# A change to a kernel

A Trainium2 kernel in raw Bass. Each change is traced through the code before it is run; then its result is given, and at the end why.

## The inputs

The reference program's inputs, by name, type and shape:

~~~text
L0_attn_x: float32 [16, 256, 128]
L0_attn_w_q: float32 [128, 128]
L0_attn_w_k: float32 [128, 32]
L0_attn_w_v: float32 [128, 32]
L0_attn_w_o: float32 [128, 128]
L0_ffn_ln1_g: float32 [128]
L0_ffn_ln1_b: float32 [128]
L0_ffn_ln2_g: float32 [128]
L0_ffn_ln2_b: float32 [128]
L0_ffn_wq: float32 [128, 128]
L0_ffn_bq: float32 [128]
L0_ffn_wk: float32 [128, 128]
L0_ffn_bk: float32 [128]
L0_ffn_wv: float32 [128, 128]
L0_ffn_bv: float32 [128]
L0_ffn_wo: float32 [128, 128]
L0_ffn_bo: float32 [128]
L0_ffn_gate_w: float32 [128, 8]
L0_ffn_gate_b: float32 [8]
L0_ffn_w1: float32 [8, 128, 512]
L0_ffn_b1: float32 [8, 512]
L0_ffn_w2: float32 [8, 512, 128]
L0_ffn_b2: float32 [8, 128]
~~~

## The kernel

This version passes the check below. Parts that the changes do not touch are left out, as marked.

~~~python
from contextlib import ExitStack
import numpy as np
import concourse.bass as bass
from concourse import mybir
ALU = mybir.AluOpType
ACT = mybir.ActivationFunctionType
F32 = mybir.dt.float32
F16 = mybir.dt.float16
BF16 = mybir.dt.bfloat16
I32 = mybir.dt.int32
X = mybir.AxisListType.X
P = 128
B, S, D = 16, 256, 128
NH, NKV, HD = 16, 4, 8
# ... lines 15 to 27 left out
REGION = TOK + P
SLOTS = TOK // P + E - 1
IDLE = SLOTS - TOK // P
ROWS = E * REGION + IDLE * P
ROW = 264
PADS = 5
NCONST = dict(revexp=2 * E, base=E, ids=4, part=1, steps=E * (TOK // P), ends=E * (TOK // P), upto=E * E, slot=SLOTS * E,
              slotrow=SLOTS, half=HA, more=2 * T)
def constants():
    inv = 1.0 / np.float32(10000.0) ** (np.arange(0, HD, 2, dtype=np.float32) / np.float32(HD))
    at = np.arange(S, dtype=np.float32)[:, None] * inv[None, :].astype(np.float32)
    cos, sin = np.cos(at).astype(np.float32), np.sin(at).astype(np.float32)
# ... lines 40 to 46 left out
    small = dict(
# ... lines 48 to 52 left out
        ends=rows(np.tile(np.arange(TOK // P) * P + P - 1, (E, 1))),
        upto=rows(e[None, :] <= e[:, None]),
        slot=rows(np.repeat(np.arange(SLOTS), E)),
        slotrow=rows(np.arange(SLOTS) * P),
        half=rows(np.full(HA, -0.5)),
        more=rows([EPS] * T + [EPS * EPS / (1.0 + EPS)] * T),
    )
    small = np.concatenate([np.asarray(small[k], np.float32).reshape(P, n) for k, n in NCONST.items()], 1)
    q = np.arange(P)
    return dict(
        c_rope=np.ascontiguousarray(np.concatenate([spread(cos), spread(sin)], 1), np.float32),
        c_square=np.concatenate([np.eye(P), p < q[None, :], np.ones((P, P))], 1).astype(np.float32),
        c_small=np.ascontiguousarray(small),
        c_pick=np.where((q[:, None] < 3 * E) & (q[:, None] % E == np.arange(E * P // 2)[None, :] // (P // 2)), 0x3F803F80, 0
                        ).astype(np.uint32).view(np.float32),
    )
class Steps:
    def __init__(self, sem, names):
        self.sem, self.names = sem, names.split()
    def upto(self, n, name):
        return n * len(self.names) + self.names.index(name) + 1
class PlanSteps:
    def __init__(self, sem, names, after):
        self.sem = sem
        self.names = [names.split() + after.split() for _ in PLANS[:-1]] + [names.split()]
    def upto(self, k, name):
        return sum(len(names) for names in self.names[:k]) + self.names[k].index(name) + 1
def wait(eng, steps, n, name):
    if n >= 0:
        eng.wait_ge(steps.sem, steps.upto(n, name))
def wait_turn(eng, sem, n, buffers, each):
    eng.wait_ge(sem, (n // buffers + 1) * each)
EXPS = [(0, 2), (2, 1), (3, 2), (5, 1)]
RINGS = {'s': 2, 'p': 2}
RING_OF = dict(a="p", b="s", d_mx="s", d="p", e="s", p="p", g="p")
# ... lines 88 to 94 stand in the diff
LATE = dict(g_up="s")
ROOTS = 2
ONLY = dict(p_start=(0,), a_root=tuple(range(ROOTS)), a_pow=tuple(range(ROOTS, B)), p_bT=(0,), p_bTc=(0,), p_gain=(0,), p_scale=(0,), p_turn=(0,), p_bias=(0,), p_fold2=(0,), p_fold3=(0,), p_fold0=(0,), p_fold1=(0,), p_folds0=(0,), p_folds1=(0,), p_parts=(0,), p_rows=(0,), p_plan=tuple(last for last, *_ in PLANS), **{f"q_pad{e}": (PADDED,) for e in range(E)})
ORDER = {
    "a_add": (31, 104, 186, 264, 372, 528, 627, 765, 874, 995, 1139, 1261, 1405, 1498, 1691, 1828),
    "a_kT": (100, 158, 235, 370, 476, 614, 704, 811, 943, 1095, 1229, 1357, 1507, 1582, 1738, 1884),
    "a_kTc": (102, 161, 237, 377, 480, 619, 708, 817, 946, 1100, 1231, 1369, 1512, 1586, 1743, 1888),
    "a_load": (0, 2, 1, 3, 35, 214, 463, 661, 658, 852, 976, 1046, 1214, 1335, 1474, 1563),
    "a_pow": (175, 257, 366, 496, 626, 744, 888, 990, 1126, 1247, 1402, 1491, 1679, 1787),
    "a_qT": (99, 151, 223, 367, 450, 564, 680, 793, 927, 1072, 1179, 1327, 1495, 1580, 1735, 1858),
    "a_qTc": (101, 153, 229, 375, 455, 570, 688, 798, 930, 1079, 1197, 1333, 1505, 1589, 1740, 1877),
    "a_qkv": (24, 30, 162, 244, 352, 466, 599, 725, 844, 971, 1104, 1230, 1375, 1475, 1633, 1765),
    "a_red": (29, 38, 172, 252, 356, 486, 621, 738, 868, 982, 1121, 1244, 1398, 1484, 1664, 1784),
    "a_root": (32, 106),
    "a_rope": (28, 36, 182, 256, 362, 489, 613, 746, 859, 985, 1124, 1246, 1388, 1485, 1646, 1778),
    "a_split": (34, 120, 189, 288, 387, 533, 649, 774, 906, 1026, 1147, 1308, 1469, 1551, 1711, 1833),
    "a_sq": (26, 33, 169, 248, 355, 472, 610, 735, 853, 979, 1118, 1241, 1384, 1479, 1642, 1769),
    "a_stack": (37, 129, 206, 340, 394, 546, 656, 782, 916, 1057, 1165, 1315, 1477, 1561, 1723, 1843),
    "a_xT": (20, 25, 103, 185, 273, 404, 525, 694, 768, 889, 1036, 1156, 1305, 1413, 1566, 1696),
    "a_xTc": (21, 27, 154, 199, 275, 418, 538, 707, 776, 912, 1064, 1170, 1314, 1419, 1576, 1703),
    "b_exp0": (125, 187, 262, 413, 526, 659, 781, 897, 1015, 1150, 1285, 1411, 1565, 1627, 1794, 1976),
    "b_exp1": (131, 203, 278, 425, 545, 686, 787, 921, 1020, 1172, 1300, 1426, 1579, 1643, 1803, 1983),
    "b_exp2": (155, 226, 302, 444, 565, 693, 816, 941, 1066, 1192, 1316, 1442, 1590, 1722, 1870, 2018),
    "b_exp3": (166, 234, 315, 459, 584, 709, 828, 958, 1087, 1210, 1337, 1456, 1607, 1739, 1902, 2034),
    "b_mask0": (132, 200, 286, 419, 534, 666, 791, 903, 1021, 1155, 1291, 1431, 1581, 1637, 1806, 1992),
    "b_mask1": (152, 224, 291, 422, 553, 671, 795, 908, 1024, 1189, 1294, 1437, 1585, 1641, 1818, 1997),
    "b_mask2": (156, 228, 293, 430, 561, 691, 797, 931, 1042, 1194, 1306, 1441, 1592, 1675, 1820, 2004),
    "b_mask3": (163, 233, 326, 453, 572, 703, 832, 951, 1078, 1200, 1343, 1451, 1601, 1734, 1876, 2027),
    "b_mask4": (164, 238, 328, 465, 578, 705, 836, 954, 1083, 1205, 1349, 1455, 1606, 1737, 1885, 2039),
    "b_mask5": (170, 242, 331, 469, 593, 716, 841, 967, 1099, 1216, 1352, 1462, 1613, 1746, 1908, 2048),
    "b_sc0": (105, 165, 241, 383, 508, 631, 713, 830, 957, 1114, 1245, 1377, 1515, 1609, 1747, 1905),
    "b_sc1": (107, 173, 247, 391, 515, 646, 721, 840, 964, 1135, 1254, 1381, 1524, 1617, 1758, 1909),
    "b_sc2": (115, 179, 254, 406, 521, 651, 759, 914, 969, 1154, 1293, 1386, 1527, 1631, 1770, 1947),
    "b_sc3": (119, 180, 282, 432, 535, 669, 790, 923, 1044, 1178, 1303, 1391, 1533, 1644, 1780, 1994),
    "b_sc4": (124, 215, 287, 436, 554, 675, 799, 932, 1053, 1182, 1309, 1404, 1550, 1649, 1781, 2008),
# ... lines 130 to 178 left out
    "d_qkv0": (220, 332, 428, 581, 687, 815, 928, 1084, 1212, 1334, 1489, 1611, 1744, 1891, 2040, 2150),
    "d_qkv1": (230, 339, 462, 590, 715, 821, 937, 1096, 1215, 1338, 1511, 1622, 1750, 1897, 2045, 2156),
# ... lines 181 to 250 left out
    "g_y": (1615, 1671, 1786, 1846, 1865, 1910, 1946, 2070, 2073, 2155, 2189, 2209, 2261, 2281, 2314, 2332, 2344,
        2384, 2399, 2404, 2419, 2435, 2446, 2456, 2467, 2474, 2488, 2496, 2513, 2518, 2529, 2542, 2549, 2561, 2576,
        2583, 2588, 2598, 2600),
    "g_z": (1532, 1536, 1685, 1727, 1849, 1883, 1925, 1938, 2036, 2132, 2178, 2194, 2236, 2260, 2275, 2318, 2334,
        2364, 2390, 2397, 2410, 2413, 2432, 2441, 2454, 2463, 2477, 2486, 2498, 2510, 2521, 2531, 2538, 2551, 2564,
        2573, 2580, 2594, 2595),
    "p_bT": (297,),
    "p_bTc": (300,),
    "p_bias": (216,),
    "p_fold0": (157,),
    "p_fold1": (198,),
    "p_fold2": (202,),
    "p_fold3": (211,),
    "p_folds0": (159,),
    "p_folds1": (205,),
    "p_gain": (39,),
    "p_parts": (380,),
    "p_plan": (1371, 1948, 2302, 2376),
    "p_rows": (720,),
    "p_scale": (171,),
    "p_start": (240,),
    "p_turn": (208,),
    "q_pad0": (2185,),
    "q_pad1": (2192,),
    "q_pad2": (2197,),
    "q_pad3": (2205,),
    "q_pad4": (2211,),
    "q_pad5": (2217,),
    "q_pad6": (2223,),
    "q_pad7": (2228,),
    "w_fill": (4, 5, 6, 7, 8, 9, 10, 11, 12, 13, 14, 15, 16, 17, 18, 19, 22, 23, 40, 41, 42, 43, 44, 45, 46, 47, 48,
        49, 50, 51, 52, 53, 54, 55, 56, 57, 58, 59, 60, 61, 62, 63, 64, 65, 66, 67, 68, 69, 70, 71, 72, 73, 74, 75,
        76, 77, 78, 79, 80, 81, 82, 83, 84, 85, 86, 87, 88, 89, 90, 91, 92, 93, 94, 95, 96, 97, 98, 110, 111, 112,
        113, 114, 117, 118, 122, 123, 126, 127, 133, 134, 135, 136, 137, 138, 139, 140, 141, 142, 143, 144, 145, 146,
        147, 148, 149, 150, 190, 191, 192, 193, 194, 195, 196, 210, 267, 268, 269, 280, 281, 295, 303, 304, 305, 306,
        307, 308, 309, 316, 317, 318, 319, 320, 321, 322, 323, 324, 357, 358, 359, 360, 638, 668, 763, 1011, 1028,
        1029, 1030, 1031, 2276, 2277, 2278, 2279, 2339, 2353, 2354, 2355, 2372, 2373, 2374, 2491, 2558, 2590),
}
def ring_of(name, n):
    if name in LATE and n >= PLANS[-1][1]:
        return LATE[name]
    return RING_OF.get(name[:4]) or RING_OF[name[0]]
def plan_of(s):
    return next(k for k, (_, lo, hi) in enumerate(PLANS) if lo <= s < hi)
def batch_order():
    steps = [(rank, name, n) for name, ranks in ORDER.items()
             for n, rank in zip(ONLY.get(name, range(len(ranks))), ranks)]
    return [(name, n) for _, name, n in sorted(steps)]
def post_ln_block(nc, x, w_q, w_k, w_v, w_o, ln1_g, ln1_b, ln2_g, ln2_b, wq, bq, wk, bk, wv, bv, wo, bo,
                  gate_w, gate_b, w1, b1, w2, b2, c_rope, c_square, c_small, c_pick, out):
    with ExitStack() as ctx:
        def sb(name, shape, dt=F32):
            return ctx.enter_context(nc.sbuf_tensor(name, shape, dt))
        def psum(name, shape, dt=F32):
            return ctx.enter_context(nc.psum_tensor(name, shape, dt))
        def sem(name):
            return ctx.enter_context(nc.semaphore(name))
        def steps(name, names):
            return Steps(sem(name), names)
        routed = nc.dram_tensor("routed_rows", (ROWS, ROW), F32).ap()
        ring = {k: [psum(f"ring_{k}{j}", [P, 1024 if k == "s" else 512]) for j in range(count)]
                for k, count in RINGS.items()}
        out1 = psum("out1", [P, 512])
        out2 = psum("out2", [P, 512])
        ident = sb("ident", [P, 3 * P])
        identh = sb("identh", [P, P], F16)
        blank = sb("blank", [P, 512], F16)
        rope = sb("rope", [P, 2, T * HD])
        small = sb("small", [P, sum(NCONST.values())])
        w_qkv1 = sb("w_qkv1", [P, D + 2 * NKV * HD])
        w_raw = sb("w_raw", [P, D])
        w_out1 = sb("w_out1", [P, D])
        w_qkv2 = sb("w_qkv2", [P, 3 * D])
        w_out2 = sb("w_out2", [P, D])
        b_qkv2 = sb("b_qkv2", [P, 3 * D])
        b_out2 = sb("b_out2", [P, D])
        ln_cols = sb("ln_cols", [P, 4])
        gain2 = sb("gain2", [P, 1])
# ... lines 329 to 353 left out
        v1 = sb("v1", [P, 2, T, NKV, 2, 32])
# ... lines 355 to 430 left out
        eye, before, ones = (ident[:, j * P:(j + 1) * P] for j in range(3))
# ... lines 432 to 438 left out
        s_p = steps("s_p", "blank v1 v1a v1b v2 k2 v2a v2b ms up down")
        a_t = steps("a_t", "xT qkv")
# ... lines 441 to 457 left out
        c_p = steps("c_p", "more rstd x1")
        gain_s = steps("gain_s", "gain b1 b2 w1 w2 bv")
        fold_t = steps("fold_t", "x0 x1 x2 x3")
        fold_v = steps("fold_v", "b1 b2 w1 w2 bo")
        row_p = steps("row_p", "row")
        MAXES = " ".join(f"max{j}" for j in range(8))
        d_t = steps("d_t", "xT qkv0 qkv1")
        d_w = steps("d_w", "v0 v1")
# ... lines 466 to 469 left out
        d_v = steps("d_v", "qkv0 qkv1 hi lo")
# ... lines 471 to 493 left out
        rstd_p = steps("rstd_p", "ve x")
        y_out = [sem(f"y_out{j}") for j in range(4)]
        x_d = x.rearrange("b s d -> (b s) d")
        out_d = out.rearrange("b s d -> (b s) d")
        w1_d = w1.rearrange("e d f -> (e d) f")
        def spread_row(v):
            return v.rearrange("(a d) -> a d", a=1).broadcast_to([P, v.shape[0]])
        def halves(v):
            return v.rearrange("p (c v) (z y) -> p c (v z) y", v=2, y=16)[:, :, 0::3, 0:HD]
        QKV1 = [
            (rope[:].rearrange("p a b -> p (a b)"), c_rope), (w_qkv1[:, D:D + 32], w_k), (w_qkv1[:, D + 32:D + 64], w_v),
        ]
        CONSTS = [(ident[:, P:], c_square[:, P:]), (small[:], c_small)]
        WEIGHTS = [
            (w_out1[:], w_o), (w_qkv2[:, 0:D], wq), (w_qkv2[:, D:2 * D], wk), (w_qkv2[:, 2 * D:3 * D], wv),
            (w_out2[:], wo),
        ]
        BIASES = [
            *[(ln_cols[:, j:j + 1], v.rearrange("(d a) -> d a", a=1)) for j, v in enumerate((ln1_g, ln1_b, ln2_g, ln2_b))],
            (b_qkv2[:, 0:D], spread_row(bq)), (b_qkv2[:, D:2 * D], spread_row(bk)), (b_qkv2[:, 2 * D:3 * D], spread_row(bv)),
            (b_out2[:], spread_row(bo)), (b_gate[:, 0, :], spread_row(gate_b)), (b_gate[:, 1, :], spread_row(gate_b)),
            (w_gate[:], gate_w),
        ]
        WEIGHTS_IN = 16 * (len(WEIGHTS) + len(BIASES))
        DOWN = [(w_down[:, e * FF:(e + 1) * FF].rearrange("f (k h) -> f k h", h=D), w2[e].rearrange("(k f) h -> f k h", f=P))
                for e in range(E)]
        EXPERTS = [
            (b_rows[:], b1.rearrange("e (c f) -> (e c) f", f=P)),
            (b_cols[:, 0:E * FF // P], b1.rearrange("e f -> (e f)").rearrange("(p j) -> p j", p=P)),
            (b_cols[:, E * FF // P:], b2.rearrange("e h -> (e h)").rearrange("(p j) -> p j", p=P)),
            (pick_bits[:], c_pick),
        ]
        order = batch_order()
        READER = dict(a_xT=(a_s, "xT"), a_qkv=(a_v, "in"), a_qT=(a_wq, "qT"), a_kT=(a_wk, "kT"), d_xT=(d_s, "xT"),
                      d_qkv0=(d_v, "qkv0"), d_qkv1=(d_v, "qkv1"), d_qT=(d_wq, "qT"), d_kT=(d_wk, "kT"), d_mT=(n_s, "mT"),
                      p_bT=(bias_s, "x"), p_fold0=(fold_v, "b2"), p_fold1=(fold_v, "w2"), p_fold2=(gain_s, "bv"), p_fold3=(fold_v, "bo"), g_hT=(hT_s, "x"), g_up=(relu_s, "x"), g_down=(z_v, "z"))
# ... lines 530 to 535 stand in the diff
        for j, (name, n) in enumerate(order):
            if name == "w_fill":
                user = next((step for step in order[j:] if step[0] in READER and ring_of(*step) == "p"), None)
                fillers[n] = (shape, *user)
            elif name[:4] in TILE_SHAPE:
                shape = TILE_SHAPE[name[:4]]
            elif name in ON_TENSOR or name[:4] in ("b_sc", "d_mx", "e_sc"):
                shape = "full"
        scattered, so_far = {}, []
        for name, n in order:
            if name == "f_scatter":
                so_far.append(n)
            elif name == "g_row":
                scattered[n] = tuple(so_far)
        def bank(name, n):
            k = ring_of(name, n)
            return ring[k][turn[name, n] % RINGS[k]]
        def bankh(name, n):
            return bank(name, n)[:].bitcast(F16)
        def pipeline(parts):
            for name, n in order:
                if name in parts:
                    parts[name](n)
        def numbered(parts, stem, count, part):
            for j in range(count):
                parts[f"{stem}{j}"] = lambda n, j=j: part(n, j)
        block = ctx.enter_context(nc.Block())
        @block.sync
        def _(sp):
            def load_x(n):
                sp.dma_start(xs[:, n % 4], x_d[n * S:(n + 1) * S, :].rearrange("(t p) d -> p t d", p=P)
                             ).then_inc(x_in[n % 4], 16)
            def a_load(n):
                if n == 4:
                    for dst, src in EXPERTS:
                        sp.dma_start(dst, src).then_inc(experts_in, 16)
# ... lines 572 to 579 left out
                wait(sp, c_v, n - 4, "res")
# ... lines 581 to 598 left out
            def g_row(s):
                k = plan_of(s)
                sp.wait_ge(r_v.sem, r_v.upto(k, "row"))
                for n in (PLANS[k][0] - 1, PLANS[k][0]):
                    wait_turn(sp, rows_out[n % 2], n, 2, 16 * T)
                if s == PLANS[k][1]:
                    if k >= LAST:
                        sp.wait_ge(pads_out, 16 * E)
                        sp.wait_ge(idle_rows, 16 * IDLE)
                if s >= 8:
                    wait_turn(sp, y_out[s % 4], s - 8, 4, 16)
                at = sp.value_load(slots[0:1, 1, s:s + 1], min_val=0, max_val=ROWS - P)
                sp.dma_start(t_row[:, s % 8, :], routed[bass.ds(at, P), :]).then_inc(tile_in[s % 8], 16)
            def g_w(s):
                sp.wait_ge(r_v.sem, r_v.upto(plan_of(s), "row"))
                wait(sp, up_t, s - 8, "x")
                e = sp.value_load(slots[0:1, 0, s:s + 1], min_val=0, max_val=E - 1)
                sp.dma_start(w_up[:, s % 8, :], w1_d[bass.ds(e * P, P), :]).then_inc(w_in[s % 8], 16)
            def p_rows(n):
                sp.wait_ge(s_p.sem, s_p.upto(0, "down"))
                sp.wait_ge(parts_v.sem, parts_v.upto(0, "low"))
                for j in range(3):
                    sp.dma_start(up_parts[E * j:E * j + E, :], b_three[:, j, 0:E * FF // P]).then_inc(parts_in, 16)
                    sp.dma_start(down_parts[E * j:E * j + E, :], b_three[:, j, E * FF // P:]).then_inc(parts_in, 16)
            def q_pad(n, e):
                sp.wait_ge(pad_v.sem, pad_v.upto(0, "rows"))
                at = sp.value_load(padpos[0:1, e:e + 1], min_val=0, max_val=E * REGION - PADS * P)
                sp.dma_start(routed[bass.ds(at, PADS * P), :].rearrange("(a p) d -> p a d", p=P),
                             padrow[:].rearrange("p (a d) -> p a d", a=1).broadcast_to([P, PADS, ROW])
                             ).then_inc(pads_out, 16)
            parts = dict(a_load=a_load, d_m=d_m, g_row=g_row, g_w=g_w, p_rows=p_rows)
            numbered(parts, "q_pad", E, q_pad)
            pipeline(parts)
            for q in range(4):
                sp.wait_ge(y_out[q], 16 * len(range(q, SLOTS, 4)))
            sp.wait_ge(pads_out, 16 * E)
            sp.wait_ge(idle_rows, 16 * IDLE)
        @block.tensor
        def _(pe):
            expert_of = {}
            def claim(name, n):
                k = ring_of(name, n)
                before = turn[name, n] - RINGS[k]
# ... lines 642 to 647 stand in the diff
                shape, user, at = fillers[k]
                claim(user, at)
                spare = bank(user, at)
                if shape == "columns":
                    for c in range(4):
                        nc.tensor.matmul(spare[32 * c:32 * c + 32, 0:256], blank[:, 0:32], blank[:, 0:256],
                                         start=True, stop=True)
                else:
                    nc.tensor.matmul(spare[:, 0:256], blank[:, 0:P], blank[:, 0:256], start=True, stop=True)
            def a_xT(n):
                if n == 0:
                    pe.wait_ge(ident_in, 16)
                wait_turn(pe, x_in[n % 4], n, 4, 16)
                claim("a_xT", n)
                for t in range(T):
                    mm = nc.tensor.transpose(bank("a_xT", n)[:, t * P:(t + 1) * P], xs[:, n % 4, t, :], eye)
                mm.then_inc(a_t.sem, 1)
            def a_qkv(n):
                if n == 0:
                    pe.wait_ge(qkv1_in, 16 * len(QKV1))
                    pe.wait_ge(s_v.sem, s_v.upto(0, "wq"))
                pe.wait_ge(a_s.sem, a_s.upto(n, "xT"))
                claim("a_qkv", n)
                for t in range(T):
                    mm = nc.tensor.matmul(bank("a_qkv", n)[:, t * 256:t * 256 + 192], xT[:, t * P:(t + 1) * P], w_qkv1[:],
                                          start=True, stop=True)
                mm.then_inc(a_t.sem, 1)
            def a_qT(n):
                pe.wait_ge(a_p.sem, a_p.upto(n, "stack"))
                pe.wait_ge(s_v.sem, s_v.upto(0, "identh"))
                claim("a_qT", n)
                for g in range(G):
                    for t in range(T):
                        h = t * HT + 4 * g
                        mm = nc.tensor.transpose(bankh("a_qT", n)[:, g * S + t * P:g * S + t * P + P],
                                                 stack1[:, h:h + 4, :].rearrange("p h e -> p (h e)"), identh[:])
# ... lines 684 to 707 left out
            def c_pv(n, k):
# ... lines 709 to 711 left out
                if k == 0:
                    wait(pe, c_v, n - 1, "res")
                for c in range(4):
                    i, g, j = 2 * half + c // 2, c % 2, c // 2
                    nc.tensor.matmul(out1[32 * c:32 * c + 32, half * S:(half + 1) * S], v1[:, n % 2, 0, i, v, :],
                                     p1[:, 3 * half + g, j * 512 + v * S:j * 512 + (v + 1) * S],
                                     start=(v == 0), stop=False)
                for c in range(4):
                    i, g, j = 2 * half + c // 2, 2 * (c % 2) + v, c // 2
                    mm = nc.tensor.matmul(out1[32 * c:32 * c + 32, half * S + P:(half + 1) * S], v1[:, n % 2, 1, i, v, :],
# ... lines 722 to 750 left out
            def d_xT(n):
# ... lines 752 to 755 left out
                mm.then_inc(d_t.sem, 1)
            def d_qkv(n, t):
# ... lines 758 to 761 left out
                nc.tensor.matmul(bank(f"d_qkv{t}", n)[:, 0:3 * D], hnT[:, t * P:(t + 1) * P], w_qkv2[:],
                                 start=True, stop=True).then_inc(d_t.sem, 1)
# ... lines 764 to 776 left out
                turn_stack(HQ, bankh("d_kT", n))
            def d_mx(n, j):
                if j == 0:
                    pe.wait_ge(d_wq.sem, d_wq.upto(n, "qT"))
                    pe.wait_ge(d_wk.sem, d_wk.upto(n, "kT"))
                claim(f"d_mx{j}", n)
                t, pair, k = j // 4, j // 2 % 2, j % 2
                for g in range(2):
                    for z in range(2):
                        i = 2 * pair + z
                        mm = nc.tensor.matmul(bank(f"d_mx{j}", n)[:, z * 512 + g * S:z * 512 + (g + 1) * S],
                                              qs2[32 * i:32 * i + 32, n % 2, 2 * k + g, t * P:(t + 1) * P],
                                              kc2[32 * i:32 * i + 32, n % 2, 2 * k + g, :], start=True, stop=True)
                mm.then_inc(m_t.sem, 1)
            def d_mT(n):
                pe.wait_ge(m_v.sem, m_v.upto(n, "nm"))
                claim("d_mT", n)
                for t in range(T):
                    mm = nc.tensor.transpose(bank("d_mT", n)[0:NH, t * P:(t + 1) * P], nm2[:, t, :], eye)
                mm.then_inc(n_t.sem, 1)
            def e_sc(n, u):
                if u == 0:
                    wait_turn(pe, m_in[n % 2], n, 2, 16)
                claim(f"e_sc{u}", n)
                half, keys = u // 4, u % 2
                for v in range(2):
                    for j in range(2):
                        i, g = 2 * (u // 2 % 2) + j, 2 * half + v
                        mm = nc.tensor.matmul(bank(f"e_sc{u}", n)[:, j * 512 + v * S:j * 512 + (v + 1) * S],
                                              kc2[32 * i:32 * i + 32, n % 2, g, keys * P:(keys + 1) * P],
                                              qs2[32 * i:32 * i + 32, n % 2, g, :], start=True, stop=True)
                mm.then_inc(e_t.sem, 1)
            def f_pv(n, k):
                half, v = k // 2, k % 2
                if v == 0:
# ... lines 812 to 817 stand in the diff
                        mm = nc.tensor.matmul(out2[32 * c:32 * c + 32, half * S:(half + 1) * S],
                                              v2[:, n % 2, keys, 8 * half + 2 * c + v, :], p2[:, u, at:at + S],
                                              start=(v == 0 and keys == 0), stop=(v == 1 and keys == T - 1))
                mm.then_inc(f_t.sem, 1)
            def f_ob(n):
                pe.wait_ge(f_s.sem, f_s.upto(n, "sum"))
                turn_back(out2, sums2, f_t)
            def f_oT(n):
                pe.wait_ge(f_v.sem, f_v.upto(n, "o"))
                turn_o(out2, o2, f_t)
            def f_y(n):
                pe.wait_ge(f_s.sem, f_s.upto(n, "oT"))
                if n == 0:
                    pe.wait_ge(fold_v.sem, fold_v.upto(0, "bo"))
                for t in range(T):
                    nc.tensor.matmul(out2[:, t * D:(t + 1) * D], oT2[:, t * P:(t + 1) * P], w_out2[:], start=True, stop=False)
                    mm = nc.tensor.matmul(out2[:, t * D:(t + 1) * D], ones[0:1, :], b_out2[0:1, :], start=False, stop=True)
                mm.then_inc(f_t.sem, 1)
            def f_hT(n):
                pe.wait_ge(f_v.sem, f_v.upto(n, "x2"))
                for t in range(T):
                    mm = nc.tensor.transpose(out2[:, t * P:(t + 1) * P], r2[:, n % 2, t, :], eye)
                mm.then_inc(f_t.sem, 1)
            def f_gate(n):
                pe.wait_ge(f_s.sem, f_s.upto(n, "hT"))
                if n == 0:
                    pe.wait_ge(fold_v.sem, fold_v.upto(0, "w2"))
                for t in range(T):
                    mm = nc.tensor.matmul(out2[:, t * E:(t + 1) * E], h2T[:, t * P:(t + 1) * P], w_gate[:],
                                          start=True, stop=True)
                mm.then_inc(f_t.sem, 1)
            def f_rank(n):
                pe.wait_ge(f_v.sem, f_v.upto(n, "hot"))
                if n == 0:
                    pe.wait_ge(consts_in, 16 * len(CONSTS))
# ... lines 853 to 877 left out
            def g_hT(s):
# ... lines 879 to 881 left out
                if s < JOINED:
                    expert_of[s] = pe.value_load(slots[0:1, 0, s:s + 1], min_val=0, max_val=E - 1)
            def g_up(s):
# ... lines 885 to 890 left out
                for c in range(FC):
                    mm = nc.tensor.matmul(bank("g_up", s)[:, c * P:(c + 1) * P], w_up[:, s % 8, c * P:(c + 1) * P],
                                          t_hT[:, s % 2, :], start=True, stop=s >= JOINED)
                    if s < JOINED:
# ... lines 895 to 898 left out
                if s >= JOINED:
# ... lines 900 to 911 left out
            parts = dict(a_xT=a_xT, a_qkv=a_qkv, a_qT=a_qT, a_kT=a_kT, c_ob=c_ob, c_oT=c_oT, c_y=c_y, d_xT=d_xT,
# ... lines 913 to 923 left out
        def _(act):
# ... lines 925 to 930 left out
            def a_sq(n):
                act.wait_ge(a_t.sem, a_t.upto(n, "qkv"))
                wait(act, a_m, n - 1, "sum")
                nc.scalar.activation(sq1[:, :, :, 0:HD], bank("a_qkv", n)[:].rearrange("p (t h e) -> p t h e", t=T, e=HD)[:, :, 0:HT, :],
                                     ACT.Square, scale=float(HD) ** -0.5).then_inc(a_q.sem, 1)
            def b_tanh(n, u):
                act.wait_ge(b_t.sem, b_t.upto(n, f"sc{u}"))
                wait(act, c_t, n - 1, f"pv{u // 3 * 2 + 1}")
                nc.scalar.activation(p1[:, u], bank(f"b_sc{u}", n)[:], ACT.Tanh, scale=float(ISQ / CAP)).then_inc(b_s.sem, 1)
            def b_exp(n, k):
                u, count = EXPS[k]
                act.wait_ge(b_s.sem, b_s.upto(n, f"tanh{u + count - 1}"))
                at = p1[:, u:u + count].rearrange("p u s -> p (u s)")
                nc.scalar.activation(at, at, ACT.Exp, scale=CAP).then_inc(b_x.sem, 1)
            def c_sum(n):
                act.wait_ge(c_t.sem, c_t.upto(n, "pv3"))
                wait(act, c_t, n - 1, "ob")
# ... lines 948 to 951 left out
            def d_xTc(n):
                act.wait_ge(d_t.sem, d_t.upto(n, "xT"))
# ... lines 954 to 969 left out
            def d_vc(n, t):
                act.wait_ge(d_t.sem, d_t.upto(n, f"qkv{t}"))
                if t == 0:
                    wait(act, f_t, n - 2, "pv3")
                    act.wait_ge(c_p.sem, c_p.upto(n, "rstd"))
                nc.scalar.activation(
                    halves(v2[:, n % 2, t]), bank(f"d_qkv{t}", n)[:, 2 * D:3 * D].rearrange("p (c v e) -> p c v e", c=8, v=2),
                    ACT.Identity, scale=rl1[:, n % 2, 1, t:t + 1]).then_inc(d_w.sem, 1)
# ... lines 978 to 987 left out
            def e_exp(n, u):
                act.wait_ge(e_t.sem, e_t.upto(n, f"sc{u}"))
                wait(act, f_t, n - 1, f"pv{u // 4 * 2 + 1}")
                nc.scalar.activation(p2[:, u], bank(f"e_sc{u}", n)[:], ACT.Exp, scale=float(ISQ)).then_inc(e_s.sem, 1)
            def f_sum(n):
                act.wait_ge(f_t.sem, f_t.upto(n, "pv3"))
                wait(act, f_t, n - 1, "ob")
# ... lines 995 to 1004 left out
            def g_hTc(s):
                act.wait_ge(hT_t.sem, hT_t.upto(s, "x"))
                wait(act, up_t, s - 2, "x")
                nc.scalar.activation(t_hT[:, s % 2, :], bank("g_hT", s)[:, 0:P], ACT.Identity, scale=ln_cols[:, 2:3],
                                     bias=ln_cols[:, 3:4]).then_inc(hT_s.sem, 1)
                if s >= JOINED:
                    expert_of[s] = act.value_load(slots[0:1, 0, s:s + 1], min_val=0, max_val=E - 1)
            def g_mid(s):
                if s == JOINED:
                    act.wait_ge(bias_s.sem, bias_s.upto(0, "x"))
                act.wait_ge(up_t.sem, up_t.upto(s, "x"))
                wait(act, down_t, s - 2, "x")
                if s < JOINED:
# ... lines 1018 to 1025 left out
            parts = dict(a_xTc=a_xTc, a_sq=a_sq, c_sum=c_sum, c_oTc=c_oTc, d_xTc=d_xTc, d_mTc=d_mTc, d_m=d_m, f_sum=f_sum, f_oTc=f_oTc,
# ... lines 1027 to 1033 left out
        def _(dve):
# ... lines 1035 to 1056 left out
            def a_rope(n):
# ... lines 1058 to 1060 left out
                wait(dve, c_t, n - 2, "pv3")
                got = bank("a_qkv", n)[:].rearrange("p (t e) -> p t e", t=T)
                nc.vector.tensor_copy(
                    v1[:, n % 2].rearrange("p t i v (z y) -> p t i (v z) y", y=16)[:, :, :, 0::3, 0:HD],
# ... lines 1065 to 1075 left out
            def a_red(n):
                dve.wait_ge(a_q.sem, a_q.upto(n, "sq"))
                wait(dve, a_p, n - 1, "rms")
                nc.vector.tensor_reduce(ss1[:], sq1[:].rearrange("p t h e -> p (t h) e"), X, ALU.add
                                        ).then_inc(a_m.sem, 1)
            def a_root(n):
                dve.wait_ge(a_m.sem, a_m.upto(n, "sum"))
                wait(dve, root_v, n - 1, "ym2")
# ... lines 1084 to 1103 left out
            def a_split(n):
# ... lines 1105 to 1110 left out
                wait(dve, a_u, n - 1, "kT")
# ... lines 1112 to 1115 left out
            def a_qTc(n):
                dve.wait_ge(a_u.sem, a_u.upto(n, "qT"))
                wait(dve, b_t, n - 2, "sc5")
                nc.vector.tensor_copy(qs1[:, n % 2].rearrange("p g s -> p (g s)"), bankh("a_qT", n)).then_inc(a_wq.sem, 1)
            def a_kTc(n):
                dve.wait_ge(a_u.sem, a_u.upto(n, "kT"))
                wait(dve, b_t, n - 2, "sc5")
                nc.vector.tensor_copy(kT1[:, n % 2, :], bankh("a_kT", n)[:, 0:S]).then_inc(a_wk.sem, 1)
            def d_qTc(n):
                dve.wait_ge(d_u.sem, d_u.upto(n, "qT"))
                wait(dve, e_t, n - 2, "sc7")
                nc.vector.tensor_copy(qs2[:, n % 2].rearrange("p g s -> p (g s)"), bankh("d_qT", n)).then_inc(d_wq.sem, 1)
            def d_kTc(n):
                dve.wait_ge(d_u.sem, d_u.upto(n, "kT"))
                wait(dve, e_t, n - 2, "sc7")
# ... lines 1131 to 1143 left out
                for t in range(T):
                    last = nc.vector.bn_stats(st_[:, t, :], r[:, t, :])
                last.then_inc(steps_.sem, 1)
                dve.wait_ge(steps_.sem, steps_.upto(n, "st"))
                for t in range(T):
                    last = nc.vector.bn_aggr(mv[:, t, :], st_[:, t, :])
                last.then_inc(steps_.sem, 1)
            def c_r(n):
                dve.wait_ge(c_t.sem, c_t.upto(n, "y"))
                wait(dve, c_p, n - 2, "x1")
                wait(dve, d_t, n - 2, "xT")
                nc.vector.tensor_tensor(r1[:, n % 2], out1[:, 0:T * D].rearrange("p (t d) -> p t d", t=T), xs[:, n % 4],
                                        ALU.add).then_inc(c_v.sem, 1)
            def c_mo(n):
                dve.wait_ge(c_v.sem, c_v.upto(n, "res"))
                moments(r1[:, n % 2], st1, mv1[:, n % 2], n, c_v)
            def norm(dst, src, mv, rl):
                for t in range(T):
                    last = nc.vector.tensor_scalar(dst(t), src[:, t, :], mv[:, t, 0:1], rl[:, t:t + 1],
                                                   ALU.subtract, ALU.mult)
                return last
            def p_folds(n, j):
                dve.wait_ge(fold_t.sem, fold_t.upto(0, f"x{j}"))
                got = bank(f"p_fold{j}", n)
                if j == 0:
                    nc.vector.tensor_tensor(b_qkv2[:], got[:, 0:3 * D], b_qkv2[:], ALU.add).then_inc(fold_v.sem, 1)
                    nc.vector.tensor_tensor(
                        b_gate[:], got[:, 3 * D:3 * D + E].rearrange("p (a e) -> p a e", a=1).broadcast_to([P, T, E]),
                        b_gate[:], ALU.add).then_inc(fold_v.sem, 1)
                else:
                    nc.vector.scalar_tensor_tensor(w_qkv2[:], got[:, 0:3 * D], -1.0 / D, w_qkv2[:], ALU.mult, ALU.add
                                                   ).then_inc(fold_v.sem, 1)
                    nc.vector.scalar_tensor_tensor(w_gate[:], got[:, 3 * D:3 * D + E], -1.0 / D, w_gate[:], ALU.mult, ALU.add
                                                   ).then_inc(fold_v.sem, 1)
            def p_bias(n):
# ... lines 1179 to 1185 stand in the diff
                    if n == 0:
                        dve.wait_ge(fold_v.sem, fold_v.upto(0, "b2"))
                rl = rl1[:, n % 2, 1, t:t + 1]
                nc.vector.scalar_tensor_tensor(
                    qk2[:].rearrange("p (a t x) -> p a t x", a=2, t=T)[:, :, t, :],
                    bank(f"d_qkv{t}", n)[:, 0:2 * D].rearrange("p (a x) -> p a x", a=2), rl,
                    b_qkv2[:, 0:2 * D].rearrange("p (a x) -> p a x", a=2), ALU.mult, ALU.add).then_inc(d_v.sem, 1)
            def d_hi(n):
                dve.wait_ge(d_v.sem, d_v.upto(n, "qkv1"))
                wait(dve, d_u, n - 1, "kT")
                q3 = qk2[:].rearrange("p (h e) -> p h e", e=HD)
                nc.vector.tensor_copy(stack2[:, :, 0:HD], q3).then_inc(d_v.sem, 1)
            def d_lo(n):
                dve.wait_ge(d_v.sem, d_v.upto(n, "hi"))
                q3 = qk2[:].rearrange("p (h e) -> p h e", e=HD)
                nc.vector.tensor_tensor(stack2[:, 0:HQ, 2 * HD:3 * HD], q3[:, 0:HQ], stack2[:, 0:HQ, 0:HD],
                                        ALU.subtract)
                nc.vector.tensor_tensor(stack2[:, HQ:, HD:2 * HD], q3[:, HQ:], stack2[:, HQ:, 0:HD],
                                        ALU.subtract).then_inc(d_v.sem, 1)
            def d_max(n, j):
                dve.wait_ge(m_t.sem, m_t.upto(n, f"max{j}"))
                if j == 0:
                    wait(dve, m_v, n - 1, "nm")
                t, pair, k = j // 4, j // 2 % 2, j % 2
                nc.vector.tensor_reduce(mx2[:, t, 2 * pair:2 * pair + 2, 2 * k:2 * k + 2],
                                        bank(f"d_mx{j}", n)[:].rearrange("p (z g s) -> p z g s", z=2, g=2),
                                        X, ALU.max).then_inc(m_v.sem, 1)
            def d_nm(n):
                dve.wait_ge(m_v.sem, m_v.upto(n, "max7"))
                wait(dve, n_t, n - 1, "mT")
                nc.vector.tensor_scalar(nm2[:].rearrange("p t h -> p (t h)"),
                                        mx2[:].rearrange("p t i g -> p (t i g)"), -1.0 / MS, -65504.0,
                                        ALU.mult, ALU.max).then_inc(m_v.sem, 1)
            def f_o(n):
                dve.wait_ge(f_t.sem, f_t.upto(n, "ob"))
                normalise(out2, rec2, o2, n, f_v)
            def f_r(n):
                dve.wait_ge(f_t.sem, f_t.upto(n, "y"))
                dve.wait_ge(c_p.sem, c_p.upto(n, "x1"))
                wait(dve, f_p, n - 2, "sum")
                nc.vector.tensor_tensor(r2[:, n % 2], out2[:, 0:T * D].rearrange("p (t d) -> p t d", t=T), x1[:, n % 4],
                                        ALU.add).then_inc(f_v.sem, 1)
            def f_mo(n):
                dve.wait_ge(f_v.sem, f_v.upto(n, "x2"))
                wait(dve, row_p, n - 1, "row")
# ... lines 1231 to 1277 left out
            def p_plan(n):
                k = [last for last, *_ in PLANS].index(n)
                last, lo, hi = PLANS[k]
                c, final = hi - lo, k == LAST
# ... lines 1282 to 1296 left out
                nc.vector.tensor_tensor(below[:], const["upto"].rearrange("p (e k) -> p e k", e=E),
                                        under(ntile[:], E), ALU.mult).then_inc(r_v.sem, 1)
# ... lines 1299 to 1339 left out
            def g_z(s):
                h, q = s % 2, s % 8
                dve.wait_ge(down_t.sem, down_t.upto(s, "x"))
                wait(dve, y_v, s - 2, "y")
# ... lines 1344 to 1355 left out
            parts = dict(a_rope=a_rope, a_add=a_add, a_red=a_red, a_root=a_root, a_split=a_split, a_qTc=a_qTc, a_kTc=a_kTc, c_o=c_o, c_r=c_r,
# ... lines 1357 to 1363 left out
        def _(pool):
            nc.gpsimd.memset(blank[:], 1.0).then_inc(s_p.sem, 1)
            nc.gpsimd.memset(v1[:], 0.0).then_inc(s_p.sem, 1)
            pool.wait_ge(s_p.sem, s_p.upto(0, "v1"))
            for v in range(2):
                nc.gpsimd.memset(v1[:].rearrange("p a t i v e -> p (a t i) v e")[:, :, v, 16 * v + HD:16 * v + 2 * HD],
# ... lines 1370 to 1381 left out
            def a_pow(n):
# ... lines 1383 to 1396 left out
                        nc.gpsimd.tensor_scalar(root1[:, 0], root1[:, 1], -0.5, 1.5, ALU.mult, ALU.add
                                                ).then_inc(turn_p.sem, 1)
                        then("f0")
                        nc.gpsimd.tensor_tensor(turns1[:, 0], root1[:, 0], y, ALU.mult).then_inc(turn_p.sem, 1)
                        then("y0")
                        y = turns1[:, 0]
                nc.gpsimd.tensor_scalar(root1[:, 0], root1[:, 1], 0.375, -1.25, ALU.mult, ALU.add).then_inc(turn_p.sem, 1)
                then("f1")
                nc.gpsimd.tensor_tensor(turns1[:, 1], root1[:, 0], root1[:, 1], ALU.mult).then_inc(turn_p.sem, 1)
                then("fh")
                nc.gpsimd.tensor_scalar(root1[:, 0], turns1[:, 1], 1.875, None, ALU.add).then_inc(turn_p.sem, 1)
                then("f2")
                wait(pool, a_v, n - 1, "qn")
                nc.gpsimd.tensor_tensor(rs1[:], root1[:, 0], y, ALU.mult).then_inc(a_p.sem, 1)
            def b_mask(n, u):
                done = [k for k, (u0, count) in enumerate(EXPS) if u0 <= u < u0 + count][0]
                pool.wait_ge(b_x.sem, b_x.upto(n, f"exp{done}"))
                if u % 3 < 2:
                    w = p1[:, u].rearrange("p (i s) -> p i s", i=4)[:, :, 0:P]
                else:
                    w = p1[:, u].rearrange("p (i s) -> p i s", i=8)
                nc.gpsimd.affine_select(out=w, in_=w, compare_op=ALU.is_ge, fill=0.0, base=0,
                                        pattern=[[0, w.shape[1]], [1, P]], channel_multiplier=-1).then_inc(b_p.sem, 1)
            def move(dst, src):
                return nc.gpsimd.tensor_scalar(dst, src, 1.0, None, ALU.mult)
            def a_stack(n):
                pool.wait_ge(a_v.sem, a_v.upto(n, "lo"))
                s4 = stack1[:].rearrange("p (t h) e -> p t h e", t=T)
                move(s4[:, :, 0:NH, HD:2 * HD], s4[:, :, 0:NH, 0:HD])
                move(s4[:, :, 0:NH, 2 * HD:3 * HD], s4[:, :, 0:NH, 3 * HD:])
                move(s4[:, :, NH:, HD:2 * HD], s4[:, :, NH:, 3 * HD:])
                move(s4[:, :, NH:, 2 * HD:3 * HD], s4[:, :, NH:, 0:HD]).then_inc(a_p.sem, 1)
            def d_stack(n):
                pool.wait_ge(d_v.sem, d_v.upto(n, "lo"))
                move(stack2[:, 0:HQ, HD:2 * HD], stack2[:, 0:HQ, 0:HD])
                move(stack2[:, HQ:, 2 * HD:3 * HD], stack2[:, HQ:, 0:HD]).then_inc(d_p.sem, 1)
# ... lines 1433 to 1438 stand in the diff
                nc.gpsimd.tensor_tensor(rl1[:, n % 2].rearrange("p k t -> p (k t)"), ve1[:].rearrange("p k t -> p (k t)"),
                                        half[:, 0:2 * T], ALU.pow).then_inc(c_p.sem, 1)
            def c_x1(n):
                pool.wait_ge(c_p.sem, c_p.upto(n, "rstd"))
                wait(pool, f_v, n - 4, "x2")
                wait(pool, f_p, n - 4, "sum")
                for t in range(T):
                    last = nc.gpsimd.tensor_scalar(x1[:, n % 4, t, :], r1[:, n % 2, t, :], mv1[:, n % 2, t, 0:1],
                                                   rl1[:, n % 2, 0, t:t + 1], ALU.subtract, ALU.mult)
                last.then_inc(c_p.sem, 1)
            def f_pow(n):
                pool.wait_ge(f_v.sem, f_v.upto(n, "mv"))
                nc.gpsimd.tensor_scalar(ve3[:], mv3[:, :, 1], EPS, None, ALU.add).then_inc(f_p.sem, 1)
                pool.wait_ge(f_p.sem, f_p.upto(n, "ve"))
                nc.gpsimd.tensor_tensor(rl3[:], ve3[:], half[:, 0:T], ALU.pow).then_inc(f_p.sem, 1)
            def f_res(n):
                pool.wait_ge(f_v.sem, f_v.upto(n, "x2"))
                if n >= 2:
                    wait_turn(pool, rows_out[n % 2], n - 2, 2, 16 * T)
                nc.gpsimd.tensor_tensor(row[:, n % 2, :, D:2 * D], x1[:, n % 4], r2[:, n % 2], ALU.add).then_inc(f_p.sem, 1)
                if n == 0:
                    pool.wait_ge(s_v.sem, s_v.upto(0, "padcol"))
                nc.gpsimd.tensor_scalar(row[:, n % 2, :, 2 * D].bitcast(I32), const["ids"].rearrange("p (b t) -> p b t", b=2)[:, n % 2],
                                        float((n // 2 + 1) * 2 * S), None, ALU.add).then_inc(f_p.sem, 1)
            def f_ln(n):
                pool.wait_ge(f_p.sem, f_p.upto(n, "rstd"))
                if n >= 2:
                    wait_turn(pool, rows_out[n % 2], n - 2, 2, 16 * T)
                for t in range(T):
                    last = nc.gpsimd.tensor_scalar(row[:, n % 2, t, 0:D], r2[:, n % 2, t, :], mv3[:, t, 0:1], rl3[:, t:t + 1],
                                                   ALU.subtract, ALU.mult)
                last.then_inc(row_p.sem, 1)
            def f_scatter(n):
                if n == PADDED + 1:
                    pool.wait_ge(pads_out, 16 * E)
# ... lines 1474 to 1492 left out
            parts = dict(g_rs=g_rs, g_out=g_out, a_pow=a_pow, a_stack=a_stack, c_pow=c_pow, c_x1=c_x1, d_stack=d_stack, f_pow=f_pow,
# ... lines 1494 to 1513 left out
~~~

## The check

Each version is built for the chip and then run in the instruction-level simulator with its race detector on. The run must end, and the outputs must be finite and agree with the reference within bounds. A version can fail by a data race, a semaphore race, a deadlock, NaN or inf, wrong values, a read of memory that it has not written, or a refusal by the build. The simulator fills memory that was never written with NaN and refuses most reads of bytes that still belong to an earlier tile.

## Change 1, to the kernel above

~~~diff
--- before.py
+++ after.py
@@ -88,7 +88,7 @@
 PLANS = [(7, 0, 9), (11, 9, 17), (14, 17, 23), (15, 23, SLOTS)]
 LAST = len(PLANS) - 1
 PADDED = B - 3
-JOINED = PLANS[LAST][1]
+JOINED = PLANS[LAST - 1][1]
 TILE_SHAPE = dict(c_pv="columns", f_pv="columns", d_mT="columns")
 ON_TENSOR = set("p_fold0 p_fold1 p_fold2 p_fold3 a_xT a_qkv a_qT a_kT c_ob c_oT c_y d_xT d_qkv0 d_qkv1 d_qT d_kT f_ob f_oT f_y f_hT f_gate f_rank"
                 " p_bT g_hT g_up g_down w_fill".split())
@@ -530,6 +530,7 @@
         READER.update({f"b_sc{j}": (b_s, f"tanh{j}") for j in range(6)})
         READER.update({f"e_sc{j}": (e_s, f"exp{j}") for j in range(8)})
         READER.update({f"d_mx{j}": (m_v, f"max{j}") for j in range(8)})
+        VALUES = dict(d_qkv0="v0", d_qkv1="v1")
         turns = {k: [step for step in order if step[0] in READER and ring_of(*step) == k] for k in RINGS}
         turn = {step: j for k in RINGS for j, step in enumerate(turns[k])}
         fillers, shape = {}, "full"
@@ -642,6 +643,8 @@
                 if before >= 0:
                     user, at = turns[k][before]
                     wait(pe, READER[user][0], at, READER[user][1])
+                    if user in VALUES:
+                        pe.wait_ge(d_w.sem, d_w.upto(at, VALUES[user]))
             def w_fill(k):
                 if k == 0:
                     pe.wait_ge(s_p.sem, s_p.upto(0, "blank"))
@@ -812,6 +815,7 @@
                     pe.wait_ge(e_s.sem, e_s.upto(n, f"exp{4 * half + 3}"))
                 if k == 0:
                     wait(pe, f_v, n - 1, "rb1")
+                    pe.wait_ge(d_w.sem, d_w.upto(n, "v1"))
                 for keys in range(T):
                     for c in range(4):
                         u, at = 4 * half + 2 * (c % 2) + keys, v * 512 + c // 2 * S
@@ -1179,7 +1183,7 @@
                 dve.wait_ge(fold_t.sem, fold_t.upto(0, "x3"))
                 nc.vector.tensor_tensor(b_out2[:], bank("p_fold3", n)[:, 0:D], b_out2[:], ALU.add).then_inc(fold_v.sem, 1)
             def d_b(n, t):
-                dve.wait_ge(d_w.sem, d_w.upto(n, f"v{t}"))
+                dve.wait_ge(d_t.sem, d_t.upto(n, f"qkv{t}"))
                 if t == 0:
                     wait(dve, d_v, n - 1, "lo")
                     dve.wait_ge(c_p.sem, c_p.upto(n, "rstd"))
@@ -1433,6 +1437,7 @@
             def c_pow(n):
                 pool.wait_ge(c_v.sem, c_v.upto(n, "mv"))
                 wait(pool, d_v, n - 2, "qkv1")
+                wait(pool, d_w, n - 2, "v1")
                 nc.gpsimd.tensor_tensor(ve1[:], mv1[:, n % 2, :, 1].rearrange("p (a t) -> p a t", a=1).broadcast_to([P, 2, T]),
                                         const["more"].rearrange("p (k t) -> p k t", t=T), ALU.add).then_inc(c_p.sem, 1)
                 pool.wait_ge(c_p.sem, c_p.upto(n, "more"))
~~~

### Trace

1. The hunks, in order.
 - `JOINED` moves from `PLANS[LAST][1]` = 23 to `PLANS[LAST - 1][1]` = 17. It touches g_hT, g_up, g_hTc and g_mid for s = 17..22.
 - New table `VALUES` maps d_qkv0 to v0 and d_qkv1 to v1.
 - `claim` adds a d_w wait on the tensor queue when the ring's previous user is d_qkv0 or d_qkv1.
 - `f_pv` adds `d_w.upto(n, "v1")` at k = 0, which guards v2.
 - `d_b` swaps its wait on d_w `v{t}` for a wait on d_t `qkv{t}`. It touches the PSUM bank of d_qkv{t}.
 - `c_pow` adds a d_w wait for n - 2, which guards rl1.

2. JOINED. For s = 17..22 the expert number is now loaded on the scalar queue in `g_hTc`, and on the tensor queue in `g_up` instead of in `g_hT`. Are the slots written by then? `g_hTc` waits for `hT_t.upto(s, "x")`. The row tile that g_hT transposes is loaded by `g_row`, which waits for r_v "row" of plan 2. The wait by which `g_hT` takes that tile is left out. In `g_mid`, `if s == JOINED` now waits for bias_s at s = 17. The bias_s producer follows p_bT, at rank 297, far ahead of plan 2 at rank 2302. The g_up destination is chosen by `LATE` through `PLANS[-1][1]` = 23, not by JOINED, so slots 17..22 stay on ring p. The JOINED branch bodies in `g_up` and `g_mid` are left out, so no fault can be drawn from them.

3. `claim`. Steps d_w = "v0 v1" and d_t = "xT qkv0 qkv1". For n = 0, a successor of d_qkv0 waits for d_w >= 1, and one of d_qkv1 for d_w >= 2. For n = 7 the values are 15 and 16, for n = 15 they are 31 and 32. `READER` gives only d_v, signalled by d_b. With d_b no longer behind d_vc, the extra wait is what keeps a new matmul off the bank until the scalar read ends. `w_fill` also goes through `claim`, so fillers are covered. Both waits are on increasing counts, each raised by one engine.

4. Could these waits lock? d_vc n, t needs d_t qkv{t}, c_p rstd of n, and f_t pv3 of n - 2. The old d_b needed d_w before signalling d_v, so the tensor queue already depended on d_vc by way of d_v. The added waits name the same predecessors. No new cycle.

5. v2. d_vc writes `v2[:, n % 2, t]`; f_pv reads v2 for both t. At n = 0 the wait is d_w >= 2, at n = 15 it is >= 32, covering both writes. The reverse direction is held by `wait(act, f_t, n - 2, "pv3")`. Closed.

6. rl1. c_pow n rewrites `rl1[:, n % 2]`, read by d_b and d_vc of n - 2. Its waits are d_v qkv1 and now d_w v1; at n = 2 that is d_w >= 2. Both of these readers are covered.

7. d_b. At n = 0, t = 0 the tensor engine raises d_t to 2. The scalar queue then runs
 `bank(f"d_qkv{t}", n)[:, 2 * D:3 * D]` after `act.wait_ge(d_t.sem, ...qkv{t})` and c_p rstd.
 The vector queue runs `bank(f"d_qkv{t}", n)[:, 0:2 * D]` after the same d_t value, c_p rstd, and at n = 0 fold_v b2. Is there another edge between them? d_b's remaining wait, d_v "lo" of n - 1, is the vector engine's own count. d_vc's `f_t` pv3 of n - 2 is an older trip. For t = 1 both wait for only d_t qkv1; d_vc 1 follows d_vc 0 on its own queue. Neither waits for the other in any trip.

8. Do they share a bank? Ring p tensors are `[P, 512]` fp32, 2048 bytes per partition, exactly one 2 KiB bank. Columns 0..255 and 256..383 lie in that one bank, on all 128 partitions, so all four quadrants. The columns are disjoint, but the Trainium skill (PSUM — Partial Sum Buffer) counts collisions by bank and quadrant, reads against reads included: scalar read with vector read raised the error on every execute, with disjoint columns too, and returned wrong data. The hardware does not arbitrate.

9. Does timing separate them? Both can be released by the same tensor increment. At n = 7, t = 1, d_t reaches 24 and either queue may start. Nothing in the printed waits orders one after the other; the removed d_w wait was that edge. The added waits in claim, f_pv and c_pow order later users, not this pair.

10. Remaining data hazards around d_b: qk2 is rewritten after d_v lo of n - 1, and d_stack reads stack2, not qk2. b_qkv2 is guarded at n = 0 by fold_v b2. These hold.

11. Weighing. Replacement waits for v2, rl1 and bank reuse are complete, and JOINED shows no printed fault. What stays open is the pair d_vc and d_b: two engines in one PSUM bank, same partitions, unordered, in all 16 batches and both t. The forecast is a PSUM bank conflict reported as a race; the residual doubt is whether the detector counts two reads.

Verdict before the run: it fails with a data race (chance of passing: 14 in 100).

### Result

The version failed with a data race.

~~~text
PsumBankConflict: PSUM bank conflict (core 0): DVE READ(ring_p0) and the earlier Activation READ(ring_p0) both use PSUM bank 4, partitions 0-31, and nothing orders them: the earlier instruction is Activation instruction #38 and engine DVE is only synchronized with Activation instructions through #35.
Prior Instruction I-8596 : ACT Activation wait:S[c_p]>=2 out=[dt.float32@v2_set:[[2048, 128], [64, 8], [48, 2], [1, 8]]] in=[dt.float32@ring_p0_set+256:[[512, 128], [1, 128]], 0, dt.float32@rl1_set+2:[[8, 128], [1, 1]], 0] func=ActivationFunctionType.Identity  update:S[d_w]++1
Current Instruction I-10933 : DVE TensorScalarPtr wait:S[fold_v]>=2 out=[dt.float32@qk2_set:[[512, 128], [256, 2], [1, 128]]] in=[dt.float32@ring_p0_set:[[512, 128], [1, 256]], dt.float32@rl1_set+2:[[8, 128], [1, 1]], dt.float32@b_qkv2_set:[[384, 128], [1, 256]]] op0=AluOpType.mult reverse0=False op1=AluOpType.add reverse1=False apply_transpose=False is_tensor_scalar_addr=False is_scalar_tensor_tensor=True is_tensor_tensor_scan=False negate_second_output=False  update:S[d_v]++1
~~~

## Why change 1 failed

Another version passed the same check. Against the failing version:

~~~diff
--- before.py
+++ after.py
@@ -287,7 +287,7 @@
         1029, 1030, 1031, 2276, 2277, 2278, 2279, 2339, 2353, 2354, 2355, 2372, 2373, 2374, 2491, 2558, 2590),
 }
 def ring_of(name, n):
-    if name in LATE and n >= PLANS[-1][1]:
+    if name in LATE and n >= JOINED:
         return LATE[name]
     return RING_OF.get(name[:4]) or RING_OF[name[0]]
 def plan_of(s):
@@ -530,7 +530,6 @@
         READER.update({f"b_sc{j}": (b_s, f"tanh{j}") for j in range(6)})
         READER.update({f"e_sc{j}": (e_s, f"exp{j}") for j in range(8)})
         READER.update({f"d_mx{j}": (m_v, f"max{j}") for j in range(8)})
-        VALUES = dict(d_qkv0="v0", d_qkv1="v1")
         turns = {k: [step for step in order if step[0] in READER and ring_of(*step) == k] for k in RINGS}
         turn = {step: j for k in RINGS for j, step in enumerate(turns[k])}
         fillers, shape = {}, "full"
@@ -643,8 +642,6 @@
                 if before >= 0:
                     user, at = turns[k][before]
                     wait(pe, READER[user][0], at, READER[user][1])
-                    if user in VALUES:
-                        pe.wait_ge(d_w.sem, d_w.upto(at, VALUES[user]))
             def w_fill(k):
                 if k == 0:
                     pe.wait_ge(s_p.sem, s_p.upto(0, "blank"))
@@ -815,7 +812,6 @@
                     pe.wait_ge(e_s.sem, e_s.upto(n, f"exp{4 * half + 3}"))
                 if k == 0:
                     wait(pe, f_v, n - 1, "rb1")
-                    pe.wait_ge(d_w.sem, d_w.upto(n, "v1"))
                 for keys in range(T):
                     for c in range(4):
                         u, at = 4 * half + 2 * (c % 2) + keys, v * 512 + c // 2 * S
@@ -1183,7 +1179,7 @@
                 dve.wait_ge(fold_t.sem, fold_t.upto(0, "x3"))
                 nc.vector.tensor_tensor(b_out2[:], bank("p_fold3", n)[:, 0:D], b_out2[:], ALU.add).then_inc(fold_v.sem, 1)
             def d_b(n, t):
-                dve.wait_ge(d_t.sem, d_t.upto(n, f"qkv{t}"))
+                dve.wait_ge(d_w.sem, d_w.upto(n, f"v{t}"))
                 if t == 0:
                     wait(dve, d_v, n - 1, "lo")
                     dve.wait_ge(c_p.sem, c_p.upto(n, "rstd"))
@@ -1437,7 +1433,6 @@
             def c_pow(n):
                 pool.wait_ge(c_v.sem, c_v.upto(n, "mv"))
                 wait(pool, d_v, n - 2, "qkv1")
-                wait(pool, d_w, n - 2, "v1")
                 nc.gpsimd.tensor_tensor(ve1[:], mv1[:, n % 2, :, 1].rearrange("p (a t) -> p a t", a=1).broadcast_to([P, 2, T]),
                                         const["more"].rearrange("p (k t) -> p k t", t=T), ALU.add).then_inc(c_p.sem, 1)
                 pool.wait_ge(c_p.sem, c_p.upto(n, "more"))
~~~

The cause is the wait that `d_b` lost. `d_vc` reads `bank(f"d_qkv{t}", n)[:, 2 * D:3 * D]` on the scalar engine, and `d_b` reads `[:, 0:2 * D]` of the same bank on the vector engine. After the change both start from `d_t.upto(n, f"qkv{t}")`.

The message shows n = 0, t = 0. `S[c_p]>=2` is "rstd" of batch 0, `S[fold_v]>=2` is "b2", and `rl1_set+2` is t = 0. I-8596 reads `ring_p0_set+256` for 128 columns, and I-10933 reads columns 0 to 255. A `[P, 512]` fp32 tensor is 2048 bytes per partition, one whole bank, so disjoint columns do not help. DVE is synchronised with Activation only through #35, while the read is #38.

The repair restores `dve.wait_ge(d_w.sem, d_w.upto(n, f"v{t}"))`. The activation itself raises d_w, so its read has completed before the vector read begins. That cures the fault. The unchanged kernel was protected by the same line.

The deciding rule is in the message and in the Trainium skill's PSUM page: two engines may not use one bank and quadrant at once, reads against reads included. On a chip, overlapping reads raise `PSUM_COLLISION` and mostly return wrong data, so the harm is real when the two overlap in time. This version on a chip: not run.

The trace in hindsight. Steps 7 and 8 decided it: the same d_t wait releases both readers, and both read one 2 KiB bank. Step 9 rightly identifies the removed d_w wait as the only edge. The recounts hold: d_t is 2 at n = 0, t = 0 and 24 at n = 7, t = 1, and d_w is 15 and 16 at n = 7 and 31 and 32 at n = 15.

The result settles the doubt in step 11 about "whether the detector counts two reads": it does. Step 2 met left-out JOINED bodies and drew no fault from them; its account that bias_s follows p_bT agrees with the printed `p_bT=(bias_s, "x")` in `READER`, though the code that raises bias_s is left out. The trace named no second fault.

To carry over. When a wait on another engine's reader is replaced by a wait on the producer, check whether both engines then read the same PSUM bank and quadrant. Disjoint columns and read-only access do not make that pair safe.
